# A change to a kernel

A Trainium2 kernel in raw Bass. Each change is traced through the code before it is run; then its result is given, and at the end why.

## The inputs

From the reference program:

~~~python
kernel_name = 'mk_gnn_preln_d1_gnn_r32_a978c8'
~~~

The reference program's inputs, by name, type and shape:

~~~text
x: float32 [3125, 64]
src: int32 [100000]
dst: int32 [100000]
edge_attr_64: float32 [100000, 64]
L0_gnn_enc_node_w: float32 [64, 64]
L0_gnn_enc_node_b: float32 [64]
L0_gnn_enc_edge_w: float32 [64, 64]
L0_gnn_enc_edge_b: float32 [64]
L0_gnn_ln_g: float32 [4, 64]
L0_gnn_ln_b: float32 [4, 64]
L0_gnn_mlp1_w: float32 [4, 64, 128]
L0_gnn_mlp1_b: float32 [4, 128]
L0_gnn_mlp_ln_g: float32 [4, 128]
L0_gnn_mlp_ln_b: float32 [4, 128]
L0_gnn_mlp2_w: float32 [4, 128, 64]
L0_gnn_mlp2_b: float32 [4, 64]
L0_gnn_t: float32 [4]
~~~

## The kernel

This version passes the check below. Parts that the changes do not touch are left out, as marked.

~~~python
import concourse.bass as bass
from concourse import mybir
from contextlib import ExitStack
F32 = mybir.dt.float32
BF16 = mybir.dt.bfloat16
I32 = mybir.dt.int32
U32 = mybir.dt.uint32
ALU = mybir.AluOpType
ACT = mybir.ActivationFunctionType
AX = mybir.AxisListType
N, H, E, L = 3125, 64, 100000, 4
H2 = 2 * H
# ... lines 13 to 15 left out
P = 128
SUB = 4
CH = P * SUB
NCH = 98
HALF = NCH * CH
HALF_AT = E - HALF
# ... lines 22 to 25 left out
NP, NK = 125, 25
# ... lines 27 to 32 left out
ECOLS = E // NP
HB = 10
NHB = ECOLS // HB
assert NHB % 2 == 0 and NHB * HB == ECOLS and NHB <= NCH - 4
SB = 500
NSB = E // SB
# ... lines 39 to 44 stand in the diff
        ctx.enter_context(nc.allow_non_contiguous_dma(reason="columns of parameters"))
        def sb(name, shape, dt=F32):
            return ctx.enter_context(nc.sbuf_tensor(name, shape, dt))
        def pb(name, shape, dt=F32):
            return ctx.enter_context(nc.psum_tensor(name, shape, dt))
        def sem(name):
            return ctx.enter_context(nc.semaphore(name))
# ... lines 52 to 64 stand in the diff
        t_all = sb("t_all", [P, L])
        enc_wb = sb("enc_wb", [H + 1, H])
        w1b = sb("w1b", [H + 1, L, H2])
        w2_all = sb("w2_all", [H2, L, H])
# ... lines 69 to 71 left out
        zero_row = sb("zero_row", [1, 2 * H])
        lng_all = sb("lng_all", [NP, L, H])
        lnb_all = sb("lnb_all", [NP, L, H])
        t_now = sb("t_now", [P, 1])
        w1_now = sb("w1_now", [H + 1, H2])
        w2_now = sb("w2_now", [H2, H])
        g1_now = sb("g1_now", [H2, 1])
# ... lines 79 to 85 stand in the diff
        seam_fall = sb("seam_fall", [H, 1])
# ... lines 87 to 95 stand in the diff
        rex = sb("rex", [P, CH])
        M = two("M", [P, CH + 1])
        S = two("S", [P, CH])
        W = two("W", [P, CH])
        sw_out = two("sw_out", [P, 2, SUB, 2, H])
# ... lines 101 to 123 left out
        fall_sb = sb("fall_sb", [NCH, 2, CH], BF16)
# ... lines 125 to 127 left out
        hi_b = sb("hi_b", [NP, ECOLS], BF16)
        lo_b = sb("lo_b", [NP, ECOLS], BF16)
        count_i = sb("count_i", [NP, NP], I32)
        count_b = sb("count_b", [NP, NP], BF16)
        hot_hi = two("hot_hi", [NP, HB, NP], BF16)
        hot_lo = two("hot_lo", [NP, HB, NK], BF16)
        hist = sb("hist", [NP, NK])
        hist_sum = sb("hist_sum", [NP, 1])
# ... lines 136 to 138 left out
        seam_col = sb("seam_col", [NP, 1])
        seam_row = sb("seam_row", [1, 4])
        seam_dst = sb("seam_dst", [H, 2], I32)
        drops = sb("drops", [NCH, 2, CH])
        drop_col = sb("drop_col", [NCH, 1])
        drop_flag = sb("drop_flag", [1, 1])
        unsorted_i = sb("unsorted_i", [1, 1], I32)
# ... lines 146 to 156 stand in the diff
        row_count = sb("row_count", [NP, 1])
        rank_row = sb("rank_row", [1, SB], I32)
        rank_cols = sb("rank_cols", [NP, ECOLS], I32)
        src_cols = sb("src_cols", [NP, ECOLS], I32)
# ... lines 161 to 164 left out
        zeros_b = sb("zeros_b", [NP, NP], BF16)
# ... lines 166 to 169 left out
        pA = pb("pA", [P, CH])
        pH = pb("pH", [P, CH])
        pX = [pb(f"pX{s}", [P, CH]) for s in range(2)]
        pR = [pb(f"pR{s}", [P, CH]) for s in range(2)]
        pT = [pb(f"pT{s}", [P, CH]) for s in range(2)]
        par_in = sem("par_in")
        dst_in = sem("dst_in")
# ... lines 177 to 183 stand in the diff
        block_in, block_seen, rank_summed, rank_mm, rank_ready, rank_stored, rank_base, rank_base_mm = (
            sem(n) for n in ("block_in", "block_seen", "rank_summed", "rank_mm", "rank_ready", "rank_stored", "rank_base", "rank_base_mm"))
        cols_in, move_in, move_ready, moved, move_free, resorted_in = (
            sem(n) for n in ("cols_in", "move_in", "move_ready", "moved", "move_free", "resorted_in"))
# ... lines 188 to 200 stand in the diff
        m_done = sem("m_done")
        d_done = sem("d_done")
        du_done = sem("du_done")
        ex_done = sem("ex_done")
        rex_done = sem("rex_done")
        sw_done = sem("sw_done")
        back_tp = sem("back_tp")
        back_sb = sem("back_sb")
# ... lines 209 to 223 left out
        sp_passed, pool_passed, pe_passed = (sem(f"{n}_passed") for n in ("sp", "pool", "pe"))
        N_PAR = 2 + 9 + 4 + 2
        def done(turn):
            return turn + (1 + PRE)
        def value(engine, v):
            return v if isinstance(v, int) else engine.snap(v)
        def edge_rows(ap, h, first):
            return ap[bass.ds(first, CH), :].rearrange("(p t) c -> p t c", t=SUB)
        block = ctx.enter_context(nc.Block())
        @block.sync
        def _(sp):
            sp.dma_start(x_in[:, :, :], x.rearrange("(p k) c -> p k c", k=NK)).then_inc(x_loaded, 16)
            def load_windows(table, signal):
                for h in range(2):
                    first = h * HALF_AT
                    sp.dma_start(dst_win[:, h, 1:], table[first:first + HALF].rearrange("(q j) -> q j", j=CH)).then_inc(signal, 16)
# ... lines 240 to 246 stand in the diff
            with sp.If(unsorted != 0):
                sp.sem_inc(rank_stored, 16)
# ... lines 249 to 260 left out
                sp.dma_start(src_cols[:, :], src.rearrange("(p c) -> p c", c=ECOLS)).then_inc(cols_in, 16)
                with sp.Fori(0, ECOLS) as c:
                    sp.wait_ge(move_free, c + 1)
# ... lines 264 to 331 stand in the diff
                q = value(sp, l * (NCH // 2))
                for s in range(2):
                    sp.wait_ge(sw_stored[s], q * 32 + 32 * (NCH // 2 + 1))
                    sp.wait_ge(m_stored[s], q * 16 + 16 * (NCH // 2 + 1))
                sp.sem_inc(sp_passed, 1)
                sp.dma_start(seam_m[:, 1:2], max_cols[:, bass.ds(seam_at, 1)]).then_inc(seam_in, 16)
                seam_row_ap = sw_rows[bass.ds(seam_at + HALF, 1), :].rearrange("o (s c) -> c (o s)", s=2)
                sp.dma_start(seam_sw1[:, :], seam_row_ap).then_inc(seam_in, 16)
                sp.wait_ge(seam_done, l + 1)
                sp.dma_start(sw_rows[bass.ds(seam_at + HALF, 1), :].rearrange("o (s c) -> c (o s)", s=2),
                             seam_sw[:, :]).then_inc(seam_stored, 16)
# ... lines 343 to 371 stand in the diff
            unsorted = pool.value_load(unsorted_i[0:1, 0:1], min_val=0, max_val=1)
            with pool.If(unsorted != 0):
                pool.sem_inc(move_free, 1)
                with pool.Fori(0, ECOLS) as c:
                    pool.wait_ge(move_in, c * 16 + 16)
                    pool.wait_ge(move_ready, c + 1)
                    pool.sem_inc(pool_passed, 1)
                    for table, rows in ((attr_sorted, move_attr), (src_sorted, move_src), (dst_sorted, move_dst)):
                        pool.indirect_dma_start(table, bass.IndirectOffsetOnAxis(move_rank[:, :].bitcast(U32), 0),
# ... lines 381 to 400 stand in the diff
                    for k in range(k0, k0 + w):
# ... lines 402 to 408 stand in the diff
        def _(act):
            for h in range(2):
                rows = slice(h * H, h * H + H)
                act.dma_start(edge_b2[rows, :], edge_b[:, None]).then_inc(par_in, 16)
            act.dma_start(t_all[:, :], t[None, :].to_broadcast([P, L])).then_inc(par_in, 16)
# ... lines 414 to 436 left out
            act.sem_inc(r_done, PRE)
            act.sem_inc(u_done, PRE)
            act.sem_inc(ex_done, PRE)
            act.sem_inc(back_sb, 2 * PRE)
            act.sem_inc(node_t_sb, PRE)
# ... lines 442 to 485 stand in the diff
                def to_sb(j):
                    act.wait_ge(node_tp, done(G0 + j))
                    act.wait_ge(y_mm, done(G0 + (j - 2)))
                    w = GROUPS[j][1]
                    act.activation(node_t[j % 2][0:H, 0:w * NP], (pA, pH)[j % 2][0:H, 0:w * NP], ACT.Copy).then_inc(node_t_sb, 1)
# ... lines 491 to 519 left out
                for j in range(NG + 1):
# ... lines 521 to 524 left out
                    if j + 2 < NG:
# ... lines 526 to 532 stand in the diff
        def _(pe):
            pe.wait_ge(consts, 8)
# ... lines 535 to 555 left out
            with pe.If(unsorted != 0):
                pe.wait_ge(rank_base, 1)
                pe.matmul(pH[0:NP, 0:1], below[:, :], row_count[:, :], start=True, stop=True).then_inc(rank_base_mm, 1)
                with pe.Fori(0, NSB) as b:
                    pe.wait_ge(rank_summed, b + 1)
                    pe.matmul(pT[0][0:1, 0:SB], ones_col[:, :], rank_part[:, :], start=True, stop=True).then_inc(rank_mm, 1)
            pe.sem_inc(attr_tp, PRE)
            pe.sem_inc(x_mm, PRE)
            pe.sem_inc(back_tp, 2 * PRE)
            pe.sem_inc(node_tp, PRE)
# ... lines 566 to 631 stand in the diff
                    pe.wait_ge(agg_done, done(G0 + j))
                    pe.wait_ge(node_t_sb, done(G0 + (j - 2)))
                    pe.sem_inc(pe_passed, 1)
                    for k in range(w):
                        last = pe.transpose((pA, pH)[j % 2][0:H, k * NP:(k + 1) * NP], agg[j % 2][:, k, :], ident[0:NP, 0:NP])
# ... lines 637 to 677 left out
        def _(dve):
# ... lines 679 to 709 left out
            for j, (k0, w) in enumerate(GROUPS):
                dve.wait_ge(enc_mm, j + 1)
                last = v.tensor_copy(z[:, k0:k0 + w, :], pX[j % 2][0:NP, 0:w * H].rearrange("p (k c) -> p k c", c=H))
                last.then_inc(enc_out, 1)
                if j == 0:
                    dve.wait_ge(order_tp, 1)
                    v.tensor_reduce(drop_flag[:, :], pT[0][0:1, 0:NCH], AX.X, ALU.max)
                    dve.drain()
# ... lines 718 to 724 stand in the diff
                v.memset(S[s][:, :], 0.0)
                v.memset(W[s][:, :], 0.0)
            dve.wait_ge(order_known, 1)
            unsorted = dve.value_load(unsorted_i[0:1, 0:1], min_val=0, max_val=1)
            with dve.If(unsorted != 0):
# ... lines 730 to 754 left out
                with dve.Fori(0, NSB) as b:
# ... lines 756 to 772 left out
                    v.tensor_copy(rank_row[:, :], pT[0][0:1, 0:SB]).then_inc(rank_ready, 1)
                dve.wait_ge(cols_in, 48)
                with dve.Fori(0, ECOLS) as c:
                    dve.wait_ge(move_free, c + 1)
# ... lines 777 to 788 stand in the diff
            v.tensor_scalar(seam_fall[:, :], seam_fall[:, :], FAR, None, ALU.mult)
# ... lines 790 to 810 left out
            def layer(l, first_layer=False):
# ... lines 812 to 817 left out
                v.tensor_copy(lng_now[:, :], lng_all[:, one, :].rearrange("p o n -> p (o n)"))
# ... lines 819 to 865 stand in the diff
                    v.tensor_reduce(hist_sum[:, :], hist[:, :], AX.X, ALU.add).then_inc(cum_step, 1)
                    v.memset(scr[:, :], 0.0)
# ... lines 868 to 873 stand in the diff
                    dve.drain()
                    v.tensor_scalar(scr[:, :], cum[:, :], float(HALF_AT), 1e9, ALU.is_le, ALU.mult)
# ... lines 876 to 887 left out
                    v.tensor_tensor(scr[:, :], scr[:, :], has_edges[:, :], ALU.mult)
                    dve.drain()
# ... lines 890 to 908 stand in the diff
                v.tensor_tensor(seam_m[:, 0:1], M[last_s][0:H, CUT_COL + 1:CUT_COL + 2], seam_fall[:, :], ALU.add)
# ... lines 910 to 999 left out
~~~

## The check

Each version is built for the chip and then run in the instruction-level simulator with its race detector on. The run must end, and the outputs must be finite and agree with the reference within bounds. A version can fail by a data race, a semaphore race, a deadlock, NaN or inf, wrong values, a read of memory that it has not written, or a refusal by the build. The simulator fills memory that was never written with NaN and refuses most reads of bytes that still belong to an earlier tile. The race detector takes semaphore waits and drains, with what follows from them, as order. Queue order serves between TensorE's matmuls and transposes, except in the row-tile case below; on another engine it does not order a compute instruction's write after an earlier compute instruction's read, whatever the distance. It also counts as data races, when nothing orders them, two engines on one PSUM bank and 32-partition quadrant, reads included; two matmuls from different row tiles of one tiling mode into one bank and quadrant; and two Pool instructions in which different Q7 cores both read or both write the same 16 partitions, the cores being counted from each operand's start partition. A wait on an engine's compute instruction covers its earlier compute instructions. Most reads of SBUF or PSUM bytes last written under another tensor's name are refused, padding included.

## Change 1, to the kernel above

~~~diff
--- before.py
+++ after.py
@@ -39,6 +39,12 @@
 assert NSB * SB == E
 EMPTY_ROW = 2 * HALF
 PRE = 2
+RING = 7
+USES = NCH // RING
+assert USES * RING == NCH
+AHEAD = RING - 1
+HOT_AT = 2
+assert HOT_AT + NHB + 4 < NCH
 def program(nc, x, src, dst, attr, enc_w, enc_b, edge_w, edge_b, ln_g, ln_b, w1, b1, g1, bb1, w2, b2, t, out):
     ctx = ExitStack()
     with ctx:
@@ -52,13 +58,13 @@
         z_rows = nc.dram_tensor("z_rows", (N, H), F32, kind="Internal").ap()
         sw_rows = nc.dram_tensor("sw_rows", (2 * HALF + 1, 2 * H), F32, kind="Internal").ap()
         max_cols = nc.dram_tensor("max_cols", (H, HALF), F32, kind="Internal").ap()
-        fall_rows = nc.dram_tensor("fall_rows", (2, HALF), BF16, kind="Internal").ap()
+        e_cols = nc.dram_tensor("e_cols", (NCH, P, CH), F32, kind="Internal").ap()
         rank_of = nc.dram_tensor("rank_of", (E,), I32, kind="Internal").ap()
         src_sorted = nc.dram_tensor("src_sorted", (E, 1), I32, kind="Internal").ap()
         dst_sorted = nc.dram_tensor("dst_sorted", (E, 1), I32, kind="Internal").ap()
         attr_sorted = nc.dram_tensor("attr_sorted", (E, H), F32, kind="Internal").ap()
         ident = sb("ident", [P, P])
-        half_sel = sb("half_sel", [2, P], BF16)
+        chunk_sel = sb("chunk_sel", [NCH, NCH], BF16)
         below = sb("below", [NP, NP])
         edge_w2 = sb("edge_w2", [P, P])
         edge_b2 = sb("edge_b2", [P, 1])
@@ -79,7 +85,8 @@
         bb1_now = sb("bb1_now", [H2, 1])
         lng_now = sb("lng_now", [NP, H])
         lnb_now = sb("lnb_now", [NP, H])
-        idx_in = [sb(f"idx_in{s}", [P, 2, SUB], I32) for s in range(2)]
+        src_win = sb("src_win", [NCH, 2, CH], I32)
+        idx_all = sb("idx_all", [P, 2, SUB, NCH], I32)
         row_idx = sb("row_idx", [NP, NK], I32)
         has_edges = sb("has_edges", [NP, NK])
         seam_end = sb("seam_end", [1, 1], I32)
@@ -87,9 +94,9 @@
         def two(name, shape, dt=F32):
             return [sb(f"{name}{s}", shape, dt) for s in range(2)]
         attr_in = two("attr_in", [P, SUB, 2, H])
-        fall_in = two("fall_in", [2, CH], BF16)
-        zsrc = two("zsrc", [P, SUB, 2, H])
-        attr_t = two("attr_t", [P, CH])
+        attr_t = sb("attr_t", [P, CH])
+        e_in = [sb(f"e_in{b}", [P, CH]) for b in range(RING)]
+        zsrc = [sb(f"zsrc{b}", [P, SUB, 2, H]) for b in range(RING)]
         r = two("r", [P, CH])
         du = two("du", [P, 2, CH])
         ex = two("ex", [P, 2, CH])
@@ -146,11 +153,11 @@
         node_i = sb("node_i", [NP, NK], I32)
         node_f = sb("node_f", [NP, NK])
         dst_all = sb("dst_all", [NP, SB], I32)
-        dst_all_f = sb("dst_all_f", [NP, SB])
-        is_node = sb("is_node", [NP, SB])
-        nth = sb("nth", [NP, SB])
-        rank_part = sb("rank_part", [NP, SB])
-        no_add = sb("no_add", [NP, SB])
+        dst_all_f = e_in[0][0:NP, 0:SB]
+        is_node = e_in[1][0:NP, 0:SB]
+        nth = e_in[2][0:NP, 0:SB]
+        rank_part = e_in[3][0:NP, 0:SB]
+        no_add = e_in[4][0:NP, 0:SB]
         ones_col = sb("ones_col", [NP, 1])
         block_count = sb("block_count", [NP, NK])
         next_rank = sb("next_rank", [NP, NK])
@@ -177,7 +184,8 @@
         x_loaded = sem("x_loaded")
         consts = sem("consts")
         dve_consts = sem("dve_consts")
-        fall_ready, fall_stored = sem("fall_ready"), sem("fall_stored")
+        fall_ready, zero_stored = sem("fall_ready"), sem("zero_stored")
+        src_in, src_f_ready, idx_tp, idx_ready = (sem(n) for n in ("src_in", "src_f_ready", "idx_tp", "idx_ready"))
         hot_ready, hot_used, hist_done, cum_step, cum_mm = (sem(n) for n in ("hot_ready", "hot_used", "hist_done", "cum_step", "cum_mm"))
         seam_known = sem("seam_known")
         order_step, order_tp, order_known = sem("order_step"), sem("order_tp"), sem("order_known")
@@ -188,13 +196,16 @@
         enc_in, enc_tp, enc_sb, enc_mm, enc_out = (sem(n) for n in ("enc_in", "enc_tp", "enc_sb", "enc_mm", "enc_out"))
         z_ready, z_stored = sem("z_ready"), sem("z_stored")
         layer_par = sem("layer_par")
-        idx_loaded = [sem(f"idx_loaded{s}") for s in range(2)]
-        loads = [sem(f"loads{s}") for s in range(2)]
-        gathered = [sem(f"gathered{s}") for s in range(2)]
+        attr_loaded = [sem(f"attr_loaded{s}") for s in range(2)]
+        e_loaded = [sem(f"e_loaded{b}") for b in range(RING)]
+        e_stored = [sem(f"e_stored{b}") for b in range(RING)]
+        gathered = [sem(f"gathered{b}") for b in range(RING)]
         m_stored = [sem(f"m_stored{s}") for s in range(2)]
         sw_stored = [sem(f"sw_stored{s}") for s in range(2)]
         attr_tp = sem("attr_tp")
         attr_sb = sem("attr_sb")
+        e_mm = sem("e_mm")
+        e_ready = sem("e_ready")
         x_mm = sem("x_mm")
         r_done = sem("r_done")
         u_done = sem("u_done")
@@ -240,7 +251,11 @@
                     tail = table[first:first + HALF - CH].rearrange("(q j) -> q j", j=CH)
                     sp.dma_start(dst_win[1:NCH, h, 0:1], tail[:, CH - 1:CH]).then_inc(signal, 16)
                 sp.dma_start(seam_dst[:, :], table[HALF_AT - 1:HALF_AT + 1][None, :].to_broadcast([H, 2])).then_inc(signal, 16)
+            def load_src(table, signal):
+                for h in range(2):
+                    sp.dma_start(src_win[:, h, :], table[h * HALF_AT:h * HALF_AT + HALF].rearrange("(q j) -> q j", j=CH)).then_inc(signal, 16)
             load_windows(dst, dst_in)
+            load_src(src, src_in)
             sp.dma_start(dst_cols[:, :], dst.rearrange("(p c) -> p c", c=ECOLS)).then_inc(cols_in, 16)
             sp.wait_ge(order_known, 1)
             unsorted = sp.value_load(unsorted_i[0:1, 0:1], min_val=0, max_val=1)
@@ -264,68 +279,61 @@
                     sp.sem_inc(sp_passed, 1)
                     sp.dma_start(move_attr[:, :], attr.rearrange("(p c) h -> p c h", c=ECOLS)[:, bass.ds(c, 1), :].rearrange("p o h -> p (o h)")).then_inc(move_in, 16)
                 sp.wait_ge(move_free, ECOLS + 1)
+                sp.wait_ge(src_in, 32)
                 load_windows(dst_sorted.rearrange("e o -> (e o)"), resorted_in)
-            def load(first_edge, s):
-                with sp.If(unsorted != 0):
-                    for h in range(2):
-                        sp.dma_start(attr_in[s][:, :, h, :], edge_rows(attr_sorted, h, first_edge + h * HALF_AT)).then_inc(loads[s], 16)
-                with sp.Else():
-                    for h in range(2):
-                        sp.dma_start(attr_in[s][:, :, h, :], edge_rows(attr, h, first_edge + h * HALF_AT)).then_inc(loads[s], 16)
-                sp.dma_start(fall_in[s][:, :], fall_rows[:, bass.ds(first_edge, CH)]).then_inc(loads[s], 16)
-            def load_idx(first_edge, s):
-                def load_from(table):
-                    for h in range(2):
-                        sp.dma_start(idx_in[s][:, h, :], table[bass.ds(first_edge + h * HALF_AT, CH)].rearrange("(p t) -> p t", t=SUB)).then_inc(idx_loaded[s], 16)
-                with sp.If(unsorted != 0):
-                    load_from(src_sorted.rearrange("e o -> (e o)"))
-                with sp.Else():
-                    load_from(src)
-            def store_m(first_edge, s, g):
-                sp.wait_ge(m_done, done(g))
-                sp.sem_inc(sp_passed, 1)
-                sp.dma_start(max_cols[:, bass.ds(first_edge, CH)], M[s][H:P, 1:CH + 1]).then_inc(m_stored[s], 16)
-            def store_sw(first_edge, s, g):
-                sp.wait_ge(back_sb, 2 * g + 2 * (1 + PRE))
-                for h in range(2):
-                    sp.dma_start(edge_rows(sw_rows, h, first_edge + h * HALF).rearrange("p t c -> p (t c)"),
-                                 sw_out[s][:, h, :, :, :].rearrange("p t s c -> p (t s c)")).then_inc(sw_stored[s], 16)
+                load_src(src_sorted.rearrange("e o -> (e o)"), resorted_in)
             for s in range(2):
                 sp.sem_inc(m_stored[s], 16)
                 sp.sem_inc(sw_stored[s], 32)
-                load_idx(s * CH, s)
+            def load_attr(table, c):
+                for h in range(2):
+                    sp.dma_start(attr_in[c % 2][:, :, h, :], edge_rows(table, h, h * HALF_AT + c * CH)).then_inc(attr_loaded[c % 2], 16)
+            def load_e(c):
+                sp.dma_start(e_in[c % RING][:, :], e_cols[c, :, :]).then_inc(e_loaded[c % RING], 16)
+            def store_m(g0, c):
+                sp.wait_ge(m_done, done(g0 + c))
+                sp.dma_start(max_cols[:, c * CH:(c + 1) * CH], M[c % 2][H:P, 1:CH + 1]).then_inc(m_stored[c % 2], 16)
+            def store_sw(g0, c):
+                sp.wait_ge(back_sb, 2 * g0 + 2 * (c + 1 + PRE))
+                for h in range(2):
+                    sp.dma_start(edge_rows(sw_rows, h, c * CH + h * HALF).rearrange("p t c -> p (t c)"),
+                                 sw_out[c % 2][:, h, :, :, :].rearrange("p t s c -> p (t s c)")).then_inc(sw_stored[c % 2], 16)
+            def first_layer(table):
+                for c in range(2):
+                    load_attr(table, c)
+                for c in range(NCH):
+                    if c + 2 < NCH:
+                        sp.wait_ge(attr_tp, done(c))
+                        load_attr(table, c + 2)
+                    sp.wait_ge(e_ready, c + 1)
+                    sp.dma_start(e_cols[c, :, :], e_in[c % RING][:, :]).then_inc(e_stored[c % RING], 16)
+                    if c >= 1:
+                        store_m(0, c - 1)
+                    if c >= 2:
+                        store_sw(0, c - 2)
+                for c in range(AHEAD):
+                    sp.wait_ge(e_stored[c], 16 * USES)
+                    sp.wait_ge(x_mm, done(NCH - RING + c))
+                    load_e(c)
             sp.wait_ge(z_ready, 1)
             sp.dma_start(z_rows.rearrange("(p k) c -> p k c", k=NK), z[:, :, :]).then_inc(z_stored, 16)
-            sp.wait_ge(fall_ready, 1)
-            for h in range(2):
-                sp.dma_start(fall_rows[h, :].rearrange("(q j) -> q j", j=CH), fall_sb[:, h, :]).then_inc(fall_stored, 16)
-            sp.dma_start(sw_rows[EMPTY_ROW:EMPTY_ROW + 1, :], zero_row[:, :]).then_inc(fall_stored, 16)
-            sp.wait_ge(fall_stored, 48)
-            for s in range(2):
-                load(s * CH, s)
-            def layer(l, seam_at):
-                def step(first, g, q, s, load_at=None, sw=True):
-                    at = first + 2 * CH if load_at is None else load_at
-                    sp.wait_ge(gathered[s], q * 128 + 128)
-                    sp.sem_inc(sp_passed, 1)
-                    load_idx(at, s)
-                    sp.wait_ge(attr_tp, done(g))
-                    sp.sem_inc(sp_passed, 1)
-                    load(at, s)
-                    store_m(first, s, g)
-                    if sw:
-                        store_sw(first - 3 * CH, 1 - s, g - 3)
-                g0, q0 = value(sp, l * NCH), value(sp, l * (NCH // 2))
-                for c in range(4):
-                    step(c * CH, g0 + c, q0 + c // 2, c % 2, sw=c >= 3)
-                with sp.Fori(2, NCH // 2 - 1) as i:
-                    first, g, q = sp.snap(i * (2 * CH)), sp.snap(g0 + i * 2), sp.snap(q0 + i)
-                    for s in range(2):
-                        step(first + s * CH, g + s, q, s)
+            sp.dma_start(sw_rows[EMPTY_ROW:EMPTY_ROW + 1, :], zero_row[:, :]).then_inc(zero_stored, 16)
+            with sp.If(unsorted != 0):
+                first_layer(attr_sorted)
+            with sp.Else():
+                first_layer(attr)
+            def next_layer(g0):
+                for c in range(NCH):
+                    sp.wait_ge(x_mm, done(g0 + (c - 1)))
+                    load_e((c + AHEAD) % NCH)
+                    if c >= 1:
+                        store_m(g0, c - 1)
+                    if c >= 2:
+                        store_sw(g0, c - 2)
+            def end_layer(l, g0, seam_at):
+                store_m(g0, NCH - 1)
                 for c in range(NCH - 2, NCH):
-                    step(c * CH, g0 + c, q0 + c // 2, c % 2, load_at=(c % 2) * CH)
-                for c in range(NCH - 3, NCH):
-                    store_sw(c * CH, c % 2, g0 + c)
+                    store_sw(g0, c)
                 if seam_at is None:
                     sp.wait_ge(seam_known, 1)
                     seam_at = sp.value_load(seam_end[0:1, 0:1], min_val=0, max_val=HALF - 1)
@@ -343,29 +351,29 @@
                 sp.wait_ge(z_ready, l + 2)
                 sp.dma_start(z_rows.rearrange("(p k) c -> p k c", k=NK), z[:, :, :]).then_inc(z_stored, 16)
                 return seam_at
-            seam_at = layer(0, None)
+            seam_at = end_layer(0, 0, None)
             with sp.Fori(1, L) as l:
-                layer(l, seam_at)
+                g0 = value(sp, l * NCH)
+                next_layer(g0)
+                end_layer(l, g0, seam_at)
             sp.wait_ge(z_stored, 16 * (L + 1))
             sp.wait_ge(out_ready, 1)
             sp.dma_start(out.rearrange("(p k) c -> p k c", k=NK), x_in[:, :, :]).then_inc(out_stored, 16)
-            for s in range(2):
-                sp.wait_ge(loads[s], 48 * (L * NCH // 2 + 1))
-                sp.wait_ge(idx_loaded[s], 32 * (L * NCH // 2 + 1))
+            for b in range(RING):
+                sp.wait_ge(e_loaded[b], 16 * ((L - 1) * USES + (1 if b < AHEAD else 0)))
             sp.wait_ge(out_stored, 16)
         @block.gpsimd
         def _(pool):
             pool.memset(ident[:, :], 0.0).then_inc(consts, 1)
             pool.memset(below[:, :], 0.0).then_inc(consts, 1)
-            pool.memset(half_sel[:, :], 0.0).then_inc(consts, 1)
+            pool.memset(chunk_sel[:, :], 0.0).then_inc(consts, 1)
             pool.wait_ge(consts, 3)
             pool.affine_select(out=ident[:, :], in_=ident[:, :], compare_op=ALU.not_equal, fill=1.0, base=0,
                                pattern=[[-1, P]], channel_multiplier=1).then_inc(consts, 1)
             pool.affine_select(out=below[:, :], in_=below[:, :], compare_op=ALU.is_ge, fill=1.0, base=0,
                                pattern=[[-1, NP]], channel_multiplier=1).then_inc(consts, 1)
-            pool.affine_select(out=half_sel[:, :].rearrange("p (m c) -> p m c", c=H),
-                               in_=half_sel[:, :].rearrange("p (m c) -> p m c", c=H), compare_op=ALU.not_equal,
-                               fill=1.0, base=0, pattern=[[-1, 2], [0, H]], channel_multiplier=1).then_inc(consts, 1)
+            pool.affine_select(out=chunk_sel[:, :], in_=chunk_sel[:, :], compare_op=ALU.not_equal, fill=1.0, base=0,
+                               pattern=[[-1, NCH]], channel_multiplier=1).then_inc(consts, 1)
             pool.iota(node_i[:, :], pattern=[[1, NK]], base=0, channel_multiplier=NK).then_inc(consts, 1)
             pool.iota(count_i[:, :], pattern=[[1, NP]], base=0, channel_multiplier=0).then_inc(consts, 1)
             pool.wait_ge(order_known, 1)
@@ -381,20 +389,22 @@
                                                 rows[:, :], None).then_inc(moved, 16)
                     pool.wait_ge(moved, c * 48 + 48)
                     pool.sem_inc(move_free, 1)
-            def layer(l):
+            pool.wait_ge(idx_ready, 2)
+            def layer(l, first_layer=False):
                 pool.wait_ge(z_stored, l * 16 + 16)
                 pool.sem_inc(pool_passed, 1)
-                with pool.Fori(0, NCH // 2) as i:
-                    g, q = pool.snap(l * NCH + i * 2), pool.snap(l * (NCH // 2) + i)
-                    for s in range(2):
-                        pool.wait_ge(x_mm, done(g + (s - 2)))
-                        pool.wait_ge(idx_loaded[s], q * 32 + 32)
+                g0 = value(pool, l * NCH)
+                for c in range(NCH):
+                    if c >= RING or not first_layer:
+                        pool.wait_ge(x_mm, done(g0 + (c - RING)))
                         pool.sem_inc(pool_passed, 1)
-                        for h in range(2):
-                            for t4 in range(SUB):
-                                pool.indirect_dma_start(
-                                    zsrc[s][:, t4, h, :], None, z_rows,
-                                    bass.IndirectOffsetOnAxis(idx_in[s][:, h, t4:t4 + 1].bitcast(U32), 0)).then_inc(gathered[s], 16)
+                    for h in range(2):
+                        for t4 in range(SUB):
+                            pool.indirect_dma_start(
+                                zsrc[c % RING][:, t4, h, :], None, z_rows,
+                                bass.IndirectOffsetOnAxis(idx_all[:, h, t4, c:c + 1].bitcast(U32), 0)).then_inc(gathered[c % RING], 16)
+                if first_layer:
+                    pool.wait_ge(zero_stored, 16)
                 pool.wait_ge(seam_stored, l * 16 + 16)
                 pool.sem_inc(pool_passed, 1)
                 for j, (k0, w) in enumerate(GROUPS):
@@ -402,7 +412,7 @@
                         pool.indirect_dma_start(
                             node_sw[:, k, :, :].rearrange("p s c -> p (s c)"), None, sw_rows,
                             bass.IndirectOffsetOnAxis(row_idx[:, k:k + 1].bitcast(U32), 0)).then_inc(node_in[j], 16)
-            layer(0)
+            layer(0, first_layer=True)
             with pool.Fori(1, L) as l:
                 layer(l)
         @block.scalar
@@ -442,44 +452,46 @@
             act.sem_inc(sd1_done, PRE)
             act.sem_inc(hid_done, PRE)
             act.sem_inc(sd2_done, PRE)
-            def layer(l):
+            def layer(l, first_layer=False):
                 act.wait_ge(layer_par, l + 1)
-                def messages(s, g):
-                    act.wait_ge(attr_tp, done(g))
-                    act.activation(attr_t[s][:, :], pA[:, :], ACT.Copy).then_inc(attr_sb, 1)
-                    act.wait_ge(x_mm, done(g))
-                    act.wait_ge(rex_done, done(g - 2))
-                    act.activation(r[s][:, :], pX[s][:, :], ACT.Relu, bias=edge_b2[:, :]).then_inc(r_done, 1)
-                    act.wait_ge(r_done, done(g))
+                g0, q0 = value(act, l * NCH), value(act, l * (NCH // 2))
+                def attr_to_sb(c):
+                    act.wait_ge(attr_tp, done(c))
+                    act.activation(attr_t[:, :], pA[:, :], ACT.Copy).then_inc(attr_sb, 1)
+                def edge_embedding(c):
+                    act.wait_ge(e_mm, c + 1)
+                    if c >= RING:
+                        act.wait_ge(e_stored[c % RING], 16 * (c // RING))
+                    act.activation(e_in[c % RING][:, :], pA[:, :], ACT.Identity, bias=edge_b2[:, :]).then_inc(e_ready, 1)
+                def messages(c):
+                    s = c % 2
+                    act.wait_ge(x_mm, done(g0 + c))
+                    act.wait_ge(rex_done, done(g0 + (c - 2)))
+                    act.activation(r[s][:, :], pX[s][:, :], ACT.Relu).then_inc(r_done, 1)
+                    act.wait_ge(r_done, done(g0 + c))
                     act.activation(du[s][:, 1, :], r[s][:, :], ACT.Copy, scale=t_now[:, 0:1]).then_inc(u_done, 1)
-                def exps(s, g):
-                    act.wait_ge(du_done, done(g))
-                    act.activation(ex[s][:, :, :], du[s][:, :, :], ACT.Exp).then_inc(ex_done, 1)
-                def copy_out(s, g, q):
-                    act.wait_ge(sw_stored[s], q * 32 + 32)
+                def exps(c):
+                    act.wait_ge(du_done, done(g0 + c))
+                    act.activation(ex[c % 2][:, :, :], du[c % 2][:, :, :], ACT.Exp).then_inc(ex_done, 1)
+                def copy_out(c):
+                    act.wait_ge(sw_stored[c % 2], q0 * 32 + (c // 2 + 1) * 32)
                     for b in range(2):
-                        act.wait_ge(back_tp, 2 * g + (2 * PRE + b + 1))
-                        act.activation(sw_out[s][:, :, 2 * b:2 * b + 2, :, :].rearrange("p h t s c -> p (t s) h c"),
+                        act.wait_ge(back_tp, 2 * g0 + 2 * c + (2 * PRE + b + 1))
+                        act.activation(sw_out[c % 2][:, :, 2 * b:2 * b + 2, :, :].rearrange("p h t s c -> p (t s) h c"),
                                        pT[b][:, :].rearrange("p (a h c) -> p a h c", a=4, h=2), ACT.Copy).then_inc(back_sb, 1)
-                def step(c, g, q, a=True, e=True, o=True):
-                    if a:
-                        messages((c + 1) % 2, g + (c + 1))
-                    if o:
-                        copy_out(c % 2, g + (c - 2), q + (c - 2) // 2)
-                    if e:
-                        exps(c % 2, g + c)
-                g0, q0 = value(act, l * NCH), value(act, l * (NCH // 2))
-                step(-1, g0, q0, e=False, o=False)
-                for c in range(2):
-                    step(c, g0, q0, o=False)
-                with act.Fori(1, NCH // 2 - 1) as i:
-                    g, q = act.snap(g0 + i * 2), act.snap(q0 + i)
-                    for c in range(2):
-                        step(c, g, q)
-                step(NCH - 2, g0, q0)
-                step(NCH - 1, g0, q0, a=False)
-                step(NCH, g0, q0, a=False, e=False)
-                step(NCH + 1, g0, q0, a=False, e=False)
+                if first_layer:
+                    attr_to_sb(0)
+                    edge_embedding(0)
+                for c in range(NCH):
+                    messages(c)
+                    if first_layer and c + 1 < NCH:
+                        attr_to_sb(c + 1)
+                    if c >= 1:
+                        copy_out(c - 1)
+                    if first_layer and c + 1 < NCH:
+                        edge_embedding(c + 1)
+                    exps(c)
+                copy_out(NCH - 1)
                 act.wait_ge(seam_max, l + 1)
                 act.activation(seam_e[:, :], seam_m[:, :], ACT.Exp).then_inc(seam_exp, 1)
                 G0 = value(act, l * NG)
@@ -526,7 +538,7 @@
                         to_sb(j + 2)
                     if j >= 1:
                         deviation2(j - 1)
-            layer(0)
+            layer(0, first_layer=True)
             with act.Fori(1, L) as l:
                 layer(l)
         @block.tensor
@@ -566,66 +578,90 @@
             pe.sem_inc(y_mm, PRE)
             pe.sem_inc(hat_tp, PRE)
             pe.sem_inc(o_mm, PRE)
+            pe.wait_ge(src_f_ready, 1)
+            for h in range(2):
+                for t4 in range(SUB):
+                    last = pe.transpose(pR[h][:, t4 * NCH:(t4 + 1) * NCH], drops[:, h, t4:CH:SUB], ident[0:NCH, 0:NCH])
+                last.then_inc(idx_tp, 1)
             def layer(l, first_layer=False):
+                g0 = value(pe, l * NCH)
                 pe.wait_ge(z_ready, l + 1)
-                def front(s, g, q):
-                    pe.wait_ge(loads[s], q * 48 + 48)
-                    pe.wait_ge(d_done, done(g - 2))
-                    pe.matmul(pR[s][:, :], half_sel[:, :], fall_in[s][:, :], start=True, stop=True)
+                if first_layer:
+                    pe.wait_ge(fall_ready, 1)
+                    pe.wait_ge(idx_ready, 2)
+                def attr_to_channels(c):
+                    pe.wait_ge(attr_loaded[c % 2], 32 * (c // 2 + 1))
+                    if c >= 1:
+                        pe.wait_ge(e_ready, c)
                     for t4 in range(SUB):
-                        last = pe.transpose(pA[:, t4:CH:SUB], attr_in[s][:, t4, :, :].rearrange("p h c -> p (h c)"), ident[:, :])
+                        last = pe.transpose(pA[:, t4:CH:SUB], attr_in[c % 2][:, t4, :, :].rearrange("p h c -> p (h c)"), ident[:, :])
                     last.then_inc(attr_tp, 1)
-                    pe.wait_ge(attr_sb, done(g))
-                    pe.matmul(pX[s][:, :], edge_w2[:, :], attr_t[s][:, :], start=True, stop=False, skip_group_check=True)
-                    pe.wait_ge(gathered[s], q * 128 + 128)
+                def edge_linear(c):
+                    pe.wait_ge(attr_sb, done(c))
+                    pe.matmul(pA[:, :], edge_w2[:, :], attr_t[:, :], start=True, stop=True).then_inc(e_mm, 1)
+                def falls(c):
+                    pe.wait_ge(d_done, done(g0 + (c - 2)))
+                    for h in range(2):
+                        pe.matmul(pR[c % 2][h * H:(h + 1) * H, :], chunk_sel[:, c:c + 1].to_broadcast([NCH, H]), fall_sb[:, h, :],
+                                  start=True, stop=True)
+                def add_edges(c):
+                    if first_layer:
+                        pe.wait_ge(e_ready, c + 1)
+                    else:
+                        pe.wait_ge(e_loaded[c % RING], value(pe, (l - 1) * (16 * USES)) + 16 * (c // RING + 1))
+                    pe.wait_ge(r_done, done(g0 + (c - 2)))
+                    pe.matmul(pX[c % 2][:, :], ident[:, :], e_in[c % RING][:, :], start=True, stop=False, skip_group_check=True)
+                def add_nodes(c):
+                    pe.wait_ge(gathered[c % RING], value(pe, l * (128 * USES)) + 128 * (c // RING + 1))
                     for t4 in range(SUB):
-                        last = pe.matmul(pX[s][:, t4:CH:SUB], zsrc[s][:, t4, :, :].rearrange("p h c -> p (h c)"), ident[:, :],
+                        last = pe.matmul(pX[c % 2][:, t4:CH:SUB], zsrc[c % RING][:, t4, :, :].rearrange("p h c -> p (h c)"), ident[:, :],
                                          start=False, stop=(t4 == SUB - 1), skip_group_check=True)
                     last.then_inc(x_mm, 1)
-                def back(s, g):
-                    pe.wait_ge(sw_done, done(g))
+                def back(c):
+                    pe.wait_ge(sw_done, done(g0 + c))
                     for b in range(2):
-                        pe.wait_ge(back_sb, 2 * g + (2 * PRE + b - 1))
+                        pe.wait_ge(back_sb, 2 * g0 + 2 * c + (2 * PRE + b - 1))
                         for t4 in range(2 * b, 2 * b + 2):
                             for n, scanned in enumerate((S, W)):
                                 at = ((t4 % 2) * 2 + n) * P
-                                last = pe.transpose(pT[b][:, at:at + P], scanned[s][:, t4:CH:SUB], ident[:, :])
+                                last = pe.transpose(pT[b][:, at:at + P], scanned[c % 2][:, t4:CH:SUB], ident[:, :])
                         last.then_inc(back_tp, 1)
-                def step(c, g, q, a=True, o=True):
-                    if a:
-                        front((c + 1) % 2, g + (c + 1), q + (c + 1) // 2)
-                    if o:
-                        back(c % 2, g + (c - 2))
-                g0, q0 = value(pe, l * NCH), value(pe, l * (NCH // 2))
-                for c in range(-1, 2):
-                    step(c, g0, q0, o=False)
-                i0 = 1
+                hist_mm = dict(skip_group_check=True)
+                def count_nodes(n):
+                    pe.wait_ge(hot_ready, n + 1)
+                    for col in range(HB):
+                        last = pe.matmul(pH[0:NP, 0:NK], hot_hi[n % 2][:, col, :], hot_lo[n % 2][:, col, :],
+                                         start=False, stop=False, **hist_mm)
+                    last.then_inc(hot_used, 1)
                 if first_layer:
-                    hist_mm = dict(skip_group_check=True)
+                    attr_to_channels(0)
+                    edge_linear(0)
                     pe.matmul(pH[0:NP, 0:NK], zeros_b[:, :], zeros_b[:, 0:NK], start=True, stop=False, **hist_mm)
-                    i0 += NHB // 2
-                    with pe.Fori(1, i0) as i:
-                        g, q = pe.snap(g0 + i * 2), pe.snap(q0 + i)
-                        for c in range(2):
-                            step(c, g, q)
-                            pe.wait_ge(hot_ready, i * 2 + (c - 1))
-                            for col in range(HB):
-                                last = pe.matmul(pH[0:NP, 0:NK], hot_hi[c][:, col, :], hot_lo[c][:, col, :],
-                                                 start=False, stop=False, **hist_mm)
-                            last.then_inc(hot_used, 1)
-                    pe.matmul(pH[0:NP, 0:NK], zeros_b[:, :], zeros_b[:, 0:NK], start=False, stop=True,
-                              **hist_mm).then_inc(hist_done, 1)
-                    pe.wait_ge(cum_step, 1)
-                    pe.matmul(pH[0:NP, 64:65], below[:, :], hist_sum[:, :], start=True, stop=True).then_inc(cum_mm, 1)
-                    pe.wait_ge(cum_step, 2)
-                    pe.transpose(pH[0:1, 128:128 + NP], seam_col[:, :], ident[0:NP, 0:NP]).then_inc(cum_mm, 1)
-                with pe.Fori(i0, NCH // 2 - 1) as i:
-                    g, q = pe.snap(g0 + i * 2), pe.snap(q0 + i)
-                    for c in range(2):
-                        step(c, g, q)
-                step(NCH - 2, g0, q0)
-                for c in range(NCH - 1, NCH + 2):
-                    step(c, g0, q0, a=False)
+                falls(0)
+                add_edges(0)
+                for c in range(NCH):
+                    add_nodes(c)
+                    if first_layer and c + 1 < NCH:
+                        attr_to_channels(c + 1)
+                    if c >= 1:
+                        back(c - 1)
+                    if first_layer and c + 1 < NCH:
+                        edge_linear(c + 1)
+                    if first_layer and 0 <= c - 1 - HOT_AT < NHB:
+                        count_nodes(c - 1 - HOT_AT)
+                    if first_layer and c - 1 - HOT_AT == NHB:
+                        pe.matmul(pH[0:NP, 0:NK], zeros_b[:, :], zeros_b[:, 0:NK], start=False, stop=True,
+                                  **hist_mm).then_inc(hist_done, 1)
+                    if first_layer and c - 1 - HOT_AT == NHB + 1:
+                        pe.wait_ge(cum_step, 1)
+                        pe.matmul(pH[0:NP, 64:65], below[:, :], hist_sum[:, :], start=True, stop=True).then_inc(cum_mm, 1)
+                    if first_layer and c - 1 - HOT_AT == NHB + 2:
+                        pe.wait_ge(cum_step, 2)
+                        pe.transpose(pH[0:1, 128:128 + NP], seam_col[:, :], ident[0:NP, 0:NP]).then_inc(cum_mm, 1)
+                    if c + 1 < NCH:
+                        falls(c + 1)
+                        add_edges(c + 1)
+                back(NCH - 1)
                 G0 = value(pe, l * NG)
                 def to_channels(j):
                     k0, w = GROUPS[j]
@@ -718,7 +754,6 @@
                     v.tensor_copy(unsorted_i[:, :], drop_flag[:, :]).then_inc(order_known, 1)
             dve.wait_ge(enc_out, NG)
             dve.sem_inc(z_ready, 1)
-            dve.sem_inc(hot_used, PRE)
             v.memset(hres[:, :, :], 0.0)
             for s in range(2):
                 v.memset(M[s][:, :], 0.0)
@@ -777,12 +812,17 @@
                     for to, table in ((move_rank, rank_cols), (move_src, src_cols), (move_dst, dst_cols)):
                         v.tensor_copy(to[:, :], table[:, bass.ds(c, 1)])
                     dve.drain().then_inc(move_ready, 1)
-                dve.wait_ge(resorted_in, 16 * 5)
+                dve.wait_ge(resorted_in, 16 * 7)
             with dve.Else():
                 dve.wait_ge(cols_in, 16)
+            dve.wait_ge(src_in, 32)
+            v.tensor_copy(drops[:, :, :], src_win[:, :, :]).then_inc(src_f_ready, 1)
             for h in range(2):
                 v.tensor_tensor(dst_d[:, h, :], dst_win[:, h, 1:], dst_win[:, h, 0:CH], ALU.not_equal)
             dve.drain()
+            for h in range(2):
+                dve.wait_ge(idx_tp, h + 1)
+                v.tensor_copy(idx_all[:, h, :, :], pR[h][:, 0:SUB * NCH].rearrange("p (t q) -> p t q", q=NCH)).then_inc(idx_ready, 1)
             v.tensor_scalar(fall_sb[:, :, :], dst_d[:, :, :], FAR, None, ALU.mult).then_inc(fall_ready, 1)
             v.tensor_tensor(seam_fall[:, :], seam_dst[:, 0:1], seam_dst[:, 1:2], ALU.not_equal)
             dve.drain()
@@ -819,47 +859,36 @@
                 v.tensor_copy(lnb_now[:, :], lnb_all[:, one, :].rearrange("p o n -> p (o n)"))
                 dve.drain().then_inc(layer_par, 1)
                 v.tensor_tensor(hres[:, :, :], hres[:, :, :], b2_all[:, one, :].to_broadcast([NP, NK, H]), ALU.add)
-                def step(c, g, q, b=True, d=True):
+                g0, q0 = value(dve, l * NCH), value(dve, l * (NCH // 2))
+                def running_max(c):
                     s, s1 = c % 2, (c - 1) % 2
-                    g_b, g_d = g + c, g + (c - 1)
-                    if b:
-                        dve.wait_ge(u_done, done(g_b))
-                        dve.wait_ge(m_stored[s], (q + c // 2) * 16 + 16)
-                        v.tensor_tensor_scan(M[s][:, 1:CH + 1], pR[s][:, :], du[s][:, 1, :], M[s1][:, CH:CH + 1], ALU.add, ALU.max)
-                        v.tensor_copy(M[s][:, 0:1], M[s1][:, CH:CH + 1]).then_inc(m_done, 1)
-                    if d:
-                        dve.wait_ge(ex_done, done(g_d))
-                        dve.wait_ge(sw_done, done(g_d - 1))
-                        v.tensor_tensor(rex[:, :], r[s1][:, :], ex[s1][:, 1, :], ALU.mult).then_inc(rex_done, 1)
-                    if b:
-                        dve.wait_ge(m_done, done(g_b))
-                        v.tensor_tensor(du[s][:, 0, :], pR[s][:, :], M[s][:, 0:CH], ALU.add).then_inc(d_done, 1)
-                    if d:
-                        dve.wait_ge(back_tp, 2 * g_d + (2 * PRE - 2))
-                        v.tensor_tensor_scan(S[s1][:, :], ex[s1][:, 0, :], ex[s1][:, 1, :], S[s][:, CH - 1:CH], ALU.mult, ALU.add)
-                    if b:
-                        dve.wait_ge(d_done, done(g_b))
-                        v.tensor_tensor(du[s][:, :, :], du[s][:, :, :], M[s][:, None, 1:CH + 1].to_broadcast([P, 2, CH]),
-                                        ALU.subtract).then_inc(du_done, 1)
-                    if d:
-                        dve.wait_ge(rex_done, done(g_d))
-                        v.tensor_tensor_scan(W[s1][:, :], ex[s1][:, 0, :], rex[:, :], W[s][:, CH - 1:CH], ALU.mult, ALU.add).then_inc(sw_done, 1)
-                g0, q0 = value(dve, l * NCH), value(dve, l * (NCH // 2))
-                step(0, g0, q0, d=False)
-                step(1, g0, q0)
-                i0 = 1
-                if first_layer:
-                    i0 += NHB // 2
-                    with dve.Fori(1, i0) as i:
-                        g, q = dve.snap(g0 + i * 2), dve.snap(q0 + i)
-                        for c in range(2):
-                            step(c, g, q)
-                            dve.wait_ge(hot_used, done(i * 2 + (c - 4)))
-                            cols = bass.ds(i * (2 * HB) + (c - 2) * HB, HB)
-                            v.tensor_tensor(hot_hi[c][:, :, :], count_b[:, None, 0:NP].to_broadcast([NP, HB, NP]),
-                                            hi_b[:, cols][:, :, None].to_broadcast([NP, HB, NP]), ALU.is_equal)
-                            v.tensor_tensor(hot_lo[c][:, :, :], count_b[:, None, 0:NK].to_broadcast([NP, HB, NK]),
-                                            lo_b[:, cols][:, :, None].to_broadcast([NP, HB, NK]), ALU.is_equal).then_inc(hot_ready, 1)
+                    dve.wait_ge(u_done, done(g0 + c))
+                    dve.wait_ge(m_stored[s], q0 * 16 + (c // 2 + 1) * 16)
+                    v.tensor_tensor_scan(M[s][:, 1:CH + 1], pR[s][:, :], du[s][:, 1, :], M[s1][:, CH:CH + 1], ALU.add, ALU.max)
+                    v.tensor_copy(M[s][:, 0:1], M[s1][:, CH:CH + 1]).then_inc(m_done, 1)
+                    dve.wait_ge(m_done, done(g0 + c))
+                    v.tensor_tensor(du[s][:, 0, :], pR[s][:, :], M[s][:, 0:CH], ALU.add).then_inc(d_done, 1)
+                    dve.wait_ge(d_done, done(g0 + c))
+                    v.tensor_tensor(du[s][:, :, :], du[s][:, :, :], M[s][:, None, 1:CH + 1].to_broadcast([P, 2, CH]),
+                                    ALU.subtract).then_inc(du_done, 1)
+                def running_sums(c):
+                    s, s1 = c % 2, (c - 1) % 2
+                    dve.wait_ge(ex_done, done(g0 + c))
+                    dve.wait_ge(sw_done, done(g0 + (c - 1)))
+                    v.tensor_tensor(rex[:, :], r[s][:, :], ex[s][:, 1, :], ALU.mult).then_inc(rex_done, 1)
+                    dve.wait_ge(back_tp, 2 * g0 + 2 * c + (2 * PRE - 2))
+                    v.tensor_tensor_scan(S[s][:, :], ex[s][:, 0, :], ex[s][:, 1, :], S[s1][:, CH - 1:CH], ALU.mult, ALU.add)
+                    dve.wait_ge(rex_done, done(g0 + c))
+                    v.tensor_tensor_scan(W[s][:, :], ex[s][:, 0, :], rex[:, :], W[s1][:, CH - 1:CH], ALU.mult, ALU.add).then_inc(sw_done, 1)
+                def node_one_hots(n):
+                    if n >= 2:
+                        dve.wait_ge(hot_used, n - 1)
+                    cols = slice(n * HB, (n + 1) * HB)
+                    v.tensor_tensor(hot_hi[n % 2][:, :, :], count_b[:, None, 0:NP].to_broadcast([NP, HB, NP]),
+                                    hi_b[:, cols][:, :, None].to_broadcast([NP, HB, NP]), ALU.is_equal)
+                    v.tensor_tensor(hot_lo[n % 2][:, :, :], count_b[:, None, 0:NK].to_broadcast([NP, HB, NK]),
+                                    lo_b[:, cols][:, :, None].to_broadcast([NP, HB, NK]), ALU.is_equal).then_inc(hot_ready, 1)
+                def node_ends_1():
                     dve.wait_ge(hist_done, 1)
                     v.tensor_copy(hist[:, :], pH[0:NP, 0:NK])
                     dve.drain()
@@ -868,6 +897,7 @@
                     dve.drain()
                     v.tensor_tensor_scan(cum[:, :], hist[:, :], scr[:, :], 0.0, ALU.add, ALU.add)
                     v.tensor_scalar(has_edges[:, :], hist[:, :], 0.0, None, ALU.is_gt)
+                def node_ends_2():
                     dve.wait_ge(cum_mm, 1)
                     dve.drain()
                     v.tensor_scalar(cum[:, :], cum[:, :], pH[0:NP, 64:65], None, ALU.add)
@@ -890,19 +920,24 @@
                     v.tensor_scalar(scr[:, :], scr[:, :], float(EMPTY_ROW), None, ALU.add)
                     dve.drain()
                     v.tensor_copy(row_idx[:, :], scr[:, :])
+                def node_ends_3():
                     dve.wait_ge(cum_mm, 2)
                     v.tensor_reduce(seam_row[:, 0:1], pH[0:1, 128:128 + NP], AX.X, ALU.min)
                     dve.drain()
                     v.tensor_scalar(seam_row[:, 1:2], seam_row[:, 0:1], -float(1 + HALF_AT), None, ALU.add)
                     dve.drain()
                     v.tensor_copy(seam_end[:, :], seam_row[:, 1:2]).then_inc(seam_known, 1)
-                with dve.Fori(i0, NCH // 2 - 1) as i:
-                    g, q = dve.snap(g0 + i * 2), dve.snap(q0 + i)
-                    for c in range(2):
-                        step(c, g, q)
-                step(NCH - 2, g0, q0)
-                step(NCH - 1, g0, q0)
-                step(NCH, g0, q0, b=False)
+                for c in range(NCH):
+                    running_max(c)
+                    running_sums(c)
+                    if first_layer and 0 <= c - HOT_AT < NHB:
+                        node_one_hots(c - HOT_AT)
+                    if first_layer and c - HOT_AT == NHB + 1:
+                        node_ends_1()
+                    if first_layer and c - HOT_AT == NHB + 2:
+                        node_ends_2()
+                    if first_layer and c - HOT_AT == NHB + 3:
+                        node_ends_3()
                 last_s = (NCH - 1) % 2
                 dve.wait_ge(sw_done, g0 + (NCH + PRE))
                 dve.wait_ge(seam_in, l * 32 + 32)
~~~

### Trace

1. The diff, in order.
- Constants: RING=7, USES=14, AHEAD=6, HOT_AT=2; NHB=80, so 2+80+4=86 < 98.
- DRAM: `fall_rows` goes, `e_cols` (98,128,512) arrives.
- SBUF: `half_sel` becomes `chunk_sel`; `src_win` and `idx_all` replace `idx_in`; `e_in` and `zsrc` are rings of 7; `attr_t` is single; five rank scratch tensors become views of `e_in[0..4]`.
- Semaphores: `zero_stored`, `src_in`, `src_f_ready`, `idx_tp`, `idx_ready`, `attr_loaded`, `e_loaded`, `e_stored`, `e_mm`, `e_ready`; `gathered` per ring slot.
- SP: loads sources once, stores the edge embedding in layer 0, reloads it in later layers.
- Pool: gathers from `idx_all` with a ring of 7.
- ACT, PE, DVE: chunk loops unrolled; layer 0 computes `e_in` through `pA`; falls come from `chunk_sel`; histogram work is spread over chunks.

2. Pool constants: three memsets, three `affine_select` and two iotas still make `consts` 8, which PE waits for. `chunk_sel` is a 98×98 identity. `falls` broadcasts one column to 64 stationary columns with K=98 and writes partitions 0-63 and 64-127 of `pR[c % 2]`. These are different column tiles and quadrants in one row tile, so no collision arises. `fall_sb` is ready through `fall_ready`.

3. Are the source indices right? `drops[:, h, t4:CH:SUB]` is [98,128]; its transpose [128,98] goes to columns t4*98. The last column is 391, within one bank. Entry p is edge 4p+t4 of chunk q, matching `edge_rows`. DVE waits `idx_tp`, copies to int, and Pool waits `idx_ready` 2. `drops` is overwritten after `dve.drain()` that follows the earlier order check. In the unsorted branch `resorted_in` counts 5+2 loads, 112, as `16 * 7` asks; `sp.wait_ge(src_in, 32)` orders the two loads of `src_win`.

4. Do the scratch views of `e_in` clash with ACT? They belong to the same tensor name. ACT first writes `e_in[0]` after `e_mm` 1, which PE reaches only after `pe.wait_ge(fall_ready, 1)`, and DVE raises that after the rank section. PE's own read of `rank_part` also precedes it. The clash is closed.

5. `pA` in layer 0, chunk 1: the transposes wait `e_ready` 1, so ACT has read chunk 0's product. ACT copies to `attr_t` after `attr_tp`; PE multiplies after `attr_sb`; ACT adds the bias after `e_mm` 2. Rewriting single `attr_t` for c+1 follows `attr_tp` of c+1, behind edge_linear(c) on PE. Closed by the PE order.

6. Does layer 0 deadlock? ACT trip c runs messages(c), attr_to_sb(c+1), copy_out(c-1), edge_embedding(c+1), exps(c). PE trip c runs add_nodes(c), attr(c+1), back(c-1), edge_linear(c+1), then falls and add_edges of c+1. back(c-1) needs `sw_done` of c-1, which follows exps(c-1) one trip earlier. ACT's copy_out(2), at trip 3, needs `sw_stored[0]` 64, from SP trip 2, which needs `e_ready` 3 from ACT trip 1. DVE chunk 2 needs `m_stored[0]` 32, from SP trip 1. No cycle. One-hots n are made at DVE trip n+2 and consumed at PE trip n+3; `hist_done` comes at PE trip 83 and is awaited at DVE trip 83; `cum_step` and `cum_mm` pair at 84 and 85. Closed.

7. DVE buffers: M, S, W and rex follow `m_done`, `sw_done` and `rex_done` waits; `du` slot 0 of chunk c follows `ex_done` of c-2, waited in running_sums(c-2); `ex` at c follows `du_done` of c, behind W scan c-2. `pR` reuse waits `d_done`; `pX` reuse waits `r_done`. Those of `pR`, `pX` and `du` order accesses two chunks apart.

8. `zsrc` ring: Pool at c=7 waits x_mm of chunk 0; `gathered` thresholds are 128*(c//7+1) plus l*1792. Chunk 97 is the 14th use of slot 6. Exact.

9. `e_loaded` counts: slot 0 gets one load at layer 0's end, then 14 per layer. Layer 1 chunk 0 waits 16; layer 2 chunk 0 waits 240 = 15*16. Slot 6 gets 14 per layer, and chunk 6 of layer 1 waits 16. The final wait asks 43 loads for slots 0-5 and 42 for slot 6. Counts agree.

10. Layer 0 stores: `sp.dma_start(e_cols[c, :, :], e_in[c % RING][:, :]).then_inc(e_stored[c % RING], 16)`. Who waits for each? ACT at c≥7 waits `e_stored[c % RING]` for 16*(c//7): at c=97 it waits `e_stored[6]` ≥ 208, covering chunk 90. The 14th store of each slot (chunks 91-97) needs 224. SP has `for c in range(AHEAD): sp.wait_ge(e_stored[c], 16 * USES)`, so c is 0 to 5: chunks 91 to 96. Is chunk 97, slot 6, awaited anywhere?

11. Following slot 6: next_layer in layer 1, c=0, waits `x_mm` of done(98-1), then `load_e((0 + AHEAD) % NCH)` writes `e_in[6]` with chunk 6. That `x_mm` shows PE read chunk 97, not that the store DMA read it. PE, ACT and DVE hold no other wait on `e_stored`; the end_layer waits concern `m_stored`, `sw_stored`, seam and z. So the store's read of `e_in[6]` and the load's write are unordered. Both go out on SP, but the Trainium skill's DMA page says two DMAs through one engine or queue are not ordered and that the completion semaphore is what orders them. At c=91 the load of `e_cols[97]` also reads DRAM written by the same unwaited store.

12. Remaining: `zero_row` now follows `z_ready` alone; its writer is in left-out lines, so nothing rests on it. Pool waits `zero_stored` before the node gather. Space grows by about 18 KB, and the total cannot be formed from the printed lines.

13. Weighing: counts, deadlock and operands close. The fault met is slot 6's last store, which no wait covers before `e_in[6]` is reloaded at the start of layer 1. It holds on every schedule, although the store would in practice long have finished. The forecast is a data race on `e_in[6]`; the doubt is whether the detector takes same-queue DMAs as ordered.

Verdict before the run: it fails with a data race (chance of passing: 15 in 100).

### Result

The version passed the check. It also gave the right result on a Trainium2 chip.

## Why change 1 passed

A near version failed with a semaphore race:

~~~text
SemaphoreRace: The program ends on core 0 but no engine of the core is ordered after these semaphore increments. Wait for each on core 0 before the program ends (a plain Pool drain also waits for Pool's own DMAs):
  semaphore $106 zero_stored: SP (I-147) (incremented it to 16)
~~~

From that version to this one:

~~~diff
--- before.py
+++ after.py
@@ -404,4 +404,6 @@
                                 zsrc[c % RING][:, t4, h, :], None, z_rows,
                                 bass.IndirectOffsetOnAxis(idx_all[:, h, t4, c:c + 1].bitcast(U32), 0)).then_inc(gathered[c % RING], 16)
+                if first_layer:
+                    pool.wait_ge(zero_stored, 16)
                 pool.wait_ge(seam_stored, l * 16 + 16)
                 pool.sem_inc(pool_passed, 1)
~~~

The version passes. `zero_stored` is new: the removed code stored the zero row under `fall_stored` and waited with `sp.wait_ge(fall_stored, 48)`. SP now issues the `zero_row` store and waits nowhere for it. The only printed wait is Pool's `pool.wait_ge(zero_stored, 16)`, before the node gather that can read `EMPTY_ROW`. The near version lacks those two lines, and its message names that semaphore: no engine is ordered after the increment to 16. The message states the rule.

The other delicate place is chunk 97's store from `e_in[6]`: `range(AHEAD)` covers slots 0 to 5 only. SP issues `store_sw(g0, c)` for chunks 96 and 97 later, and `end_layer` waits `q * 32 + 32 * (NCH // 2 + 1)`, 1600 on each `sw_stored` in layer 0, before layer 1 reloads slot 6. The Trainium skill's DMA page says a semaphore increment lands only after every earlier write from that SDMA engine. All these DMAs span 128 rows, so 16 engines each. That likely orders the store. The near version's message lists only `zero_stored`, which fits.

By that page alone, later 16-engine DMAs would seem to cover the zero row too. The checker did not accept that as ordering any engine after the increment of `zero_stored` to 16 at the program's end. A chip run of the near version: not run.

The trace in hindsight. Step 11 went wrong: "So the store's read of `e_in[6]` and the load's write are unordered." It looked for a wait on `e_stored` and dismissed the rest with "the end_layer waits concern `m_stored`, `sw_stored`, seam and z". It assumed that only a DMA's own semaphore can order it, and used the page's rule for two dependent DMAs with no semaphore wait between them. The same page's paragraph on HWDGE ordering says that the increment is strongly ordered behind earlier writes of its engine. With `store_sw` issued after the `e_cols` store, both over 16 engines, and `sp.wait_ge(sw_stored[s], ...)` before `next_layer`, the printed code gave, by that paragraph, an ordered path. Step 13's "on every schedule" falls with it, as does its "which no wait covers".

Step 12 did reach `zero_stored` and the Pool wait, but gave it half a line and did not tie it to the removed `fall_stored` wait. The other counts recounted, in steps 6, 8 and 9, stand.

To carry over. When a store's own semaphore is left unwaited, check whether a later, awaited DMA of the same queue covers all its SDMA engines before calling a data race. When a change gives a store a new semaphore and drops the old wait, check that some engine still waits for its last increment.
